# Moving the key normalisation scale in the projection phase from the Vector engine to the Scalar engine, with a new semaphore for it

A Trainium2 kernel in raw Bass, reviewed for correctness before it was run.

## The reference

~~~python
import numpy as np
import jax
import jax.numpy as jnp
def _softmax(x, axis=-1):
    return jax.nn.softmax(x, axis=axis)
def _gelu(x):
    return jax.nn.gelu(x, approximate=True)
def _silu(x):
    return jax.nn.silu(x)
def _sigmoid(x):
    return jax.nn.sigmoid(x)
def _layernorm(x, axis=-1, eps=1e-05):
    m = jnp.mean(x, axis=axis, keepdims=True)
    v = jnp.var(x, axis=axis, keepdims=True)
    return (x - m) / jnp.sqrt(v + eps)
def _scatter_add(tgt, idx, src, axis=0):
    return tgt.at[idx].add(src)
def _segment_sum(src, seg, n):
    return jax.ops.segment_sum(src, seg, n)
kernel_name = 'mk_cond_resid_d2_seqx_r8_217b00'
def setup_inputs(seed: int=0):
    np.random.seed(seed)
    _w = jnp.asarray
    def _rec_inputs():
        import jax
        import jax.numpy as jnp
        _rk = jax.random.key(seed)
        x = -0.0005207 + 1.001 * jax.random.normal(jax.random.fold_in(_rk, 1), (32, 32, 512), jnp.float32)
        _lenS = 32 - jax.random.randint(jax.random.fold_in(_rk, 7), (32,), 0, max(1, 32 // 4) + 1, jnp.int32)
        _lenS2 = 32 - jax.random.randint(jax.random.fold_in(_rk, 8), (32,), 0, max(1, 32 // 4) + 1, jnp.int32)
        itok_Bx16_0_63 = jax.random.randint(jax.random.fold_in(_rk, 11), (32, 16), 0, 64, jnp.int32)
        itok_B_207_1644 = jax.random.randint(jax.random.fold_in(_rk, 12), (32,), 207, 1645, jnp.int32)
        itok_B_0_15 = jax.random.randint(jax.random.fold_in(_rk, 13), (32,), 0, 16, jnp.int32)
        return (x, itok_Bx16_0_63, itok_B_207_1644, itok_B_0_15)
    x, itok_Bx16_0_63, itok_B_207_1644, itok_B_0_15 = _rec_inputs()
    def _L0_cond_setup():
        import jax, jax.numpy as jnp
        import numpy as np
        B, S, HID = (4, 128, 512)
        D, HQ, HK = (128, 32, 8)
        PAGES, PSIZE, NPP = (64, 32, 16)
        THETA = 10000.0
        EPS = 1e-06
        SCALE = 1.0 / float(np.sqrt(D))
        def _rmsnorm(t, w):
            var = jnp.mean(t * t, axis=-1, keepdims=True)
            return t * jax.lax.rsqrt(var + EPS) * w
        def _rope(t, pos):
            inv_freq = 1.0 / THETA ** (jnp.arange(0, D, 2, dtype=jnp.float32) / D)
            freqs = pos[..., None].astype(jnp.float32) * inv_freq
            cos = jnp.cos(freqs)[:, :, None, :]
            sin = jnp.sin(freqs)[:, :, None, :]
            t1, t2 = (t[..., :D // 2], t[..., D // 2:])
            return jnp.concatenate([t1 * cos - t2 * sin, t2 * cos + t1 * sin], axis=-1)
        key = jax.random.key(seed)
        ks = jax.random.split(key, 10)
        x = jax.random.normal(ks[0], (B, S, HID), jnp.float32)
        Wq = jax.random.normal(ks[1], (HQ * D, HID), jnp.float32) * 0.02
        Wk = jax.random.normal(ks[2], (HK * D, HID), jnp.float32) * 0.02
        Wv = jax.random.normal(ks[3], (HK * D, HID), jnp.float32) * 0.02
        Wo = jax.random.normal(ks[4], (HID, HQ * D), jnp.float32) * 0.02
        q_norm_w = jax.random.uniform(ks[5], (D,), jnp.float32)
        k_norm_w = jax.random.uniform(ks[6], (D,), jnp.float32)
        k_cache = jax.random.normal(ks[7], (PAGES, PSIZE, HK, D), jnp.float32)
        v_cache = jax.random.normal(ks[8], (PAGES, PSIZE, HK, D), jnp.float32)
        block_table = jnp.arange(B * NPP, dtype=jnp.int32).reshape(B, NPP)
        cache_seqlens = jax.random.randint(ks[9], (B,), 0, 475).astype(jnp.int32)
        return dict(x=x, Wq=Wq, Wk=Wk, Wv=Wv, Wo=Wo, q_norm_w=q_norm_w, k_norm_w=k_norm_w, k_cache=k_cache, v_cache=v_cache, block_table=block_table, cache_seqlens=cache_seqlens)
    _L0_cond_all = _L0_cond_setup()
    _L0_cond_in = {k: v for k, v in _L0_cond_all.items() if k in ('Wq', 'Wk', 'Wv', 'Wo', 'q_norm_w', 'k_norm_w', 'k_cache', 'v_cache')}
    del _L0_cond_all
    def _L1_cond_setup():
        import jax, jax.numpy as jnp
        import numpy as np
        B, C, T = (64, 32, 512)
        S, D = (16, 32)
        key = jax.random.key(seed)
        k1, k2, k3 = jax.random.split(key, 3)
        x = jax.random.normal(k1, (B, C, T), dtype=jnp.float32)
        condition = jax.random.randint(k2, (B,), 0, S, dtype=jnp.int64)
        bound = float(np.sqrt(6.0 / C))
        weights = jax.random.uniform(k3, (S, C, D), dtype=jnp.float32, minval=-bound, maxval=bound)
        return {'x': x, 'condition': condition, 'weights': weights}
    _L1_cond_all = _L1_cond_setup()
    _L1_cond_in = {k: v for k, v in _L1_cond_all.items() if k in ('weights',)}
    del _L1_cond_all
    return {'x': x, 'itok_Bx16_0_63': itok_Bx16_0_63, 'itok_B_207_1644': itok_B_207_1644, 'itok_B_0_15': itok_B_0_15, 'L0_cond_Wq': _L0_cond_in['Wq'], 'L0_cond_Wk': _L0_cond_in['Wk'], 'L0_cond_Wv': _L0_cond_in['Wv'], 'L0_cond_Wo': _L0_cond_in['Wo'], 'L0_cond_q_norm_w': _L0_cond_in['q_norm_w'], 'L0_cond_k_norm_w': _L0_cond_in['k_norm_w'], 'L0_cond_k_cache': _L0_cond_in['k_cache'], 'L0_cond_v_cache': _L0_cond_in['v_cache'], 'L1_cond_weights': _L1_cond_in['weights']}
def reference(x, itok_Bx16_0_63, itok_B_207_1644, itok_B_0_15, L0_cond_Wq, L0_cond_Wk, L0_cond_Wv, L0_cond_Wo, L0_cond_q_norm_w, L0_cond_k_norm_w, L0_cond_k_cache, L0_cond_v_cache, L1_cond_weights):
    import jax
    import jax.numpy as jnp
    def _L0_cond_ref(x, Wq, Wk, Wv, Wo, q_norm_w, k_norm_w, k_cache, v_cache, block_table, cache_seqlens):
        import jax, jax.numpy as jnp
        import numpy as np
        B, S, HID = (4, 128, 512)
        D, HQ, HK = (128, 32, 8)
        PAGES, PSIZE, NPP = (64, 32, 16)
        THETA = 10000.0
        EPS = 1e-06
        SCALE = 1.0 / float(np.sqrt(D))
        def _rmsnorm(t, w):
            var = jnp.mean(t * t, axis=-1, keepdims=True)
            return t * jax.lax.rsqrt(var + EPS) * w
        def _rope(t, pos):
            inv_freq = 1.0 / THETA ** (jnp.arange(0, D, 2, dtype=jnp.float32) / D)
            freqs = pos[..., None].astype(jnp.float32) * inv_freq
            cos = jnp.cos(freqs)[:, :, None, :]
            sin = jnp.sin(freqs)[:, :, None, :]
            t1, t2 = (t[..., :D // 2], t[..., D // 2:])
            return jnp.concatenate([t1 * cos - t2 * sin, t2 * cos + t1 * sin], axis=-1)
        bsz, seqlen, _ = x.shape
        q = jnp.einsum('bsd,ed->bse', x, Wq).reshape(bsz, seqlen, HQ, D)
        k = jnp.einsum('bsd,ed->bse', x, Wk).reshape(bsz, seqlen, HK, D)
        v = jnp.einsum('bsd,ed->bse', x, Wv).reshape(bsz, seqlen, HK, D)
        q = _rmsnorm(q, q_norm_w)
        k = _rmsnorm(k, k_norm_w)
        pos = cache_seqlens[:, None] + jnp.arange(seqlen)[None, :]
        q = _rope(q, pos)
        k = _rope(k, pos)
        L = NPP * PSIZE
        kc = k_cache[block_table].reshape(bsz, L, HK, D)
        vc = v_cache[block_table].reshape(bsz, L, HK, D)
        k_all = jnp.concatenate([kc, k], axis=1)
        v_all = jnp.concatenate([vc, v], axis=1)
        valid_c = jnp.arange(L)[None, :] < cache_seqlens[:, None]
        valid = jnp.concatenate([valid_c, jnp.ones((bsz, seqlen), dtype=bool)], axis=1)
        rep = HQ // HK
        k_all = jnp.repeat(k_all, rep, axis=2)
        v_all = jnp.repeat(v_all, rep, axis=2)
        scores = jnp.einsum('bqhd,bkhd->bhqk', q, k_all) * SCALE
        scores = jnp.where(valid[:, None, None, :], scores, -1e+30)
        probs = jax.nn.softmax(scores, axis=-1)
        o = jnp.einsum('bhqk,bkhd->bqhd', probs, v_all)
        o = o.reshape(bsz, seqlen, HQ * D)
        return jnp.einsum('bse,de->bsd', o, Wo)
    def _L1_cond_ref(x, condition, weights):
        import jax, jax.numpy as jnp
        import numpy as np
        B, C, T = (64, 32, 512)
        S, D = (16, 32)
        W = weights[condition]
        return jnp.einsum('bct,bcd->bdt', x, W)
    x = x + _L0_cond_ref(x, L0_cond_Wq, L0_cond_Wk, L0_cond_Wv, L0_cond_Wo, L0_cond_q_norm_w, L0_cond_k_norm_w, L0_cond_k_cache, L0_cond_v_cache, itok_Bx16_0_63, itok_B_207_1644)
    x = x + _L1_cond_ref(x, itok_B_0_15, L1_cond_weights)
    return x
_drawn_inputs = setup_inputs
def setup_inputs(seed=0):
    import zlib
    import numpy as np
    out = dict(_drawn_inputs(seed))
    spreads = {}
    factors = {'L0_cond_Wk': 8.0,
     'L0_cond_Wv': 8.0,
     'L0_cond_k_norm_w': 8.0,
     'L0_cond_k_cache': 4.297,
     'L0_cond_v_cache': 3.16}
    for name, (base, spread) in spreads.items():
        noise = np.random.default_rng([zlib.crc32(name.encode()), seed]).standard_normal(out[name].shape)
        drawn = base * np.exp(spread * noise) if base else spread * noise
        out[name] = jnp.asarray(drawn.astype(out[name].dtype))
    for name, factor in factors.items():
        out[name] = (out[name] * factor).astype(out[name].dtype)
    return out
~~~

## The kernel before

This version passed the check below.

Parts that the change does not touch are left out, as marked.

~~~python
from contextlib import ExitStack
import numpy as np
import concourse.bass as bass
from concourse import mybir
F32 = mybir.dt.float32
F32R = mybir.dt.float32r
I32 = mybir.dt.int32
ALU = mybir.AluOpType
ACT = mybir.ActivationFunctionType
AX = mybir.AxisListType
P = 128
B, S, HID = 32, 32, 512
D, HQ, HK = 128, 32, 8
R = HQ // HK
PAGES, PSIZE, NPP = 64, 32, 16
CACHED = NPP * PSIZE
KEYS = CACHED + S
HALF = KEYS // 2
NPG = NPP + 1
PLACES = NPP + 2
TOK = B * S
TILES = TOK // P
BT = P // S
KC = HID // P
NC_ = 512
CHUNKS = 2 * HK * D // NC_ + HQ * D // NC_
EPS = 1e-6
SCALE = 1.0 / float(np.sqrt(D))
MASKED = -1e30
UNITS = B * HK
KEPT = 2
HI_AT = (1, 3, 4, 5)
LO_AT = (2, 4, 5, 6)
GATHER_LAG = 6
GATHER_AT = (1, 3, 5, 6)
ATTN_IN = 16 * (3 + BT)
VCH = CACHED // P
TRIP = 16
MAGIC = 1.5 * 2.0 ** 23
# ... lines 40 to 42 left out
class Unit:
    def __init__(self, base, j):
        self.base, self.j = base, j
    def back(self, n):
        return Unit(self.base, self.j - n)
    def n(self, plus=0):
        return self.base + (self.j + plus)
    def static(self):
        return isinstance(self.base, int)
    def within(self, end):
        return not self.static() or 0 <= self.n() < end
    def slot(self, k):
        return self.j % k
def wait(eng, sem, value):
    if not isinstance(value, int) or value > 0:
        eng.wait_ge(sem, value)
def waits(eng, passed, pairs):
# ... lines 60 to 62 left out
class Scope:
    def __init__(self, nc):
        self.nc, self.ctx = nc, ExitStack()
    def sb(self, name, shape, dt=F32):
        return self.ctx.enter_context(self.nc.sbuf_tensor(name, shape, dt))
    def ps(self, name, shape, dt=F32):
        return self.ctx.enter_context(self.nc.psum_tensor(name, shape, dt))
    def sem(self, name):
        return self.ctx.enter_context(self.nc.semaphore(name))
# ... lines 72 to 109 left out
def page_numbers(nc, table, b):
    return nc.values_load_multi_w_load_instructions(table[0:1, bass.ds(b * NPP, NPP)], engines=(mybir.EngineType.SP,),
                                                    min_val=0, max_val=PAGES - 1,
                                                    skip_runtime_bounds_check_because="a page number is below PAGES, and the DMA that uses it is checked")[1]
def gather_values(nc, sh, v_c, par, chunks):
    for c in chunks:
# ... lines 116 to 123 left out
def load_fresh_v(nc, sh, v_f, par, b):
    src = v_f[bass.ds(b, 1)].rearrange("o s (k e d) -> s e (o k) d", e=2, d=D)
    for odd in range(2):
        nc.sync.dma_start(sh.v_fresh[odd * S:(odd + 1) * S, par, :, :], src[:, odd, :, :]).then_inc(sh.vf_in[par], 16)
def heads4(ap):
    return ap.rearrange("p (h d) -> p h d", d=D)
def project(nc, sh, xT, w_all, seq_tile, seq, inv_freq, sidx, q_w, k_w, pages, page_of_chunk, kT, v_c, iota, ident_d, kq_f, v_f):
    s = Scope(nc)
    sb, sem = s.sb, s.sem
    with s.ctx:
# ... lines 134 to 139 left out
        TD, TH = TILES * D, TILES * D // 2
# ... lines 141 to 151 left out
        ang = part(k1, 0, TH, [TILES], "td")
        turn = part(k1, TH, TH, [TILES], "td")
        sin_t = part(k1, 2 * TH, TH, [TILES], "td")
        cos_t = part(k1, 3 * TH, TH, [TILES], "td")
        rope_c = part(v1, 0, 2 * TD, [2, TILES], "qtd")
        rope_s = part(v1, 2 * TD, 2 * TD, [2, TILES], "qtd")
        sq = part(spare, 0, 2 * NC_, [2], "sn")
        raw = part(spare, 2 * NC_, 2 * NC_, [2], "sn")
        m1 = part(spare, 4 * NC_, 2 * NC_, [2], "sn")
        m2 = part(spare, 6 * NC_, 2 * NC_, [2], "sn")
        rp = part(spare, 8 * NC_, 4 * NC_, [4], "sn")
        outb = part(spare, 12 * NC_, 4 * NC_, [4], "sn")
        page_f = sb("page_f", [P, B * VCH])
        ss = sb("ss", [P, 2, 4])
        ms = sb("ms", [P, 2, 4])
        k_rs = sb("k_rs", [P, 2, 4])
        q_rs = sh.q_rs
        minus_half = sb("minus_half", [P, 4])
        QP = [s.ps(f"QP{i}", [P, NC_]) for i in range(4)]
        TP = [s.ps(f"TP{i}", [P, NC_]) for i in range(4)]
        x_in, w0_in = [sem(f"x_in{k}") for k in range(KC)], [sem(f"w0_in{k}") for k in range(KC)]
        small_in, ident_in, page_cast = sem("small_in"), sem("ident_in"), sem("page_cast")
        w_in = [sem("w_in0"), sem("w_in1")]
        x_hi_done, x_split = sem("x_hi_done"), sem("x_split")
        w0_hi_done, w0_split = sem("w0_hi_done"), sem("w0_split")
        w_hi_done, w_split = sem("w_hi_done"), sem("w_split")
        tab, trig = sem("tab"), sem("trig")
        mm_done, qp_read, m1_done = sem("mm_done"), sem("qp_read"), sem("m1_done")
        sq_done = sem("sq_done")
        ss_done, ms_done, rs_done = sem("ss_done"), sem("ms_done"), sem("rs_done")
        m2_done, add_done, rp_done = sem("m2_done"), sem("add_done"), sem("rp_done")
        t_done, t_evac = sem("t_done"), sem("t_evac")
        out_sent = sh.kqv_sent
        const_set, table_step = sem("const_set"), sem("table_step")
        KU = 2 * TILES
        NU = CHUNKS * TILES
        def kind(u):
            if not u.static():
                return "q"
            return "v" if u.n() < KU else "k" if u.n() < 2 * KU else "q"
        def turned(u):
            return u.n(-KU)
        def run(eng, step, lag):
            pairs = NU // TRIP
            for pair in range(2):
                for j in range(TRIP):
                    step(Unit(pair * TRIP, j))
            with eng.Fori(2, pairs - 1) as pair:
                for j in range(TRIP):
                    step(Unit(pair * TRIP, j))
            for j in range(TRIP + lag):
                step(Unit((pairs - 1) * TRIP, j))
        block = s.ctx.enter_context(nc.Block())
        @block.sync
        def _(sp):
            for k in range(KC):
                sp.dma_start(x_raw[:, k, :], xT[:, k, :]).then_inc(x_in[k], 16)
                sp.dma_start(w_raw[:, 0, k, :], w_all[0][:, k, :]).then_inc(w0_in[k], 16)
            for bl in range(BT):
                src = seq_tile[bl * TILES:(bl + 1) * TILES].partition_broadcast(S)
                sp.dma_start(pos_i[bl * S:(bl + 1) * S, :], src).then_inc(small_in, 16)
# ... lines 213 to 224 left out
            def early_pages(u):
                b, n = (u.n() - TRIP) // 8, u.j % 8 * 2
                if n == 0:
                    if b == 0:
                        sp.wait_ge(sh.attn_in, ATTN_IN)
                        sp.wait_ge(x_split, KC)
                    else:
                        sp.wait_ge(tab, 2)
                    early_page[:] = page_numbers(nc, sh.table, b)
                for i in (n, n + 1):
                    sp.dma_start(sh.k_raw[:, b, 1 + i, :], kT[bass.ds(early_page[i], 1)].rearrange("o d c -> d (o c)")).then_inc(sh.k_in[b], 16)
            def step(u):
                if u.static() and TRIP <= u.n() < 2 * TRIP:
                    early_pages(u)
                if u.slot(TILES) == 2 and (not u.static() or u.n() // TILES + 2 < CHUNKS):
                    chunk = Unit(u.base // TILES, u.j // TILES)
                    slot = (u.j // TILES) % 2
                    if chunk.static() and chunk.n() == 0:
                        sp.wait_ge(w0_split, KC)
                    wait(sp, w_split, chunk.n())
                    sp.dma_start(w_raw[:, slot, :, :], w_all[bass.ds(chunk.n(2), 1)].rearrange("o p k n -> p (o k) n")).then_inc(w_in[slot], 16)
                v = u.back(2)
                if not v.within(NU):
                    return
                o = v.slot(4)
                wait(sp, t_evac, v.n(1))
                tile = v.j % TILES
                if kind(v) == "v":
                    chunk = v.n() // TILES
                    dst = v_f[tile * P:(tile + 1) * P, chunk * NC_:(chunk + 1) * NC_]
                    src = outb[:, o, :]
                else:
                    col = (v.base // TILES + (v.j // TILES - 2)) * P
                    dst = kq_f[tile * BT:(tile + 1) * BT, :, bass.ds(col, P)].rearrange("b d c -> d b c")
                    src = outb[:, o, :].rearrange("p (b c) -> p b c", b=BT)
                sp.dma_start(dst, src).then_inc(out_sent[o], 16)
                if v.static() and v.n() == NU - TILES + 3:
                    sp.wait_ge(out_sent[0], 16 * ((NU - TILES) // 4 + 1))
                    for b in range(2):
                        load_fresh(nc, sh, kq_f, b, b)
# ... lines 265 to 267 left out
        def _(pe):
            for k in range(KC):
                def products(x, w, **flags):
                    for t in range(4):
                        mm = nc.tensor.matmul(QP[t][:, :], x[:, k, t * P:(t + 1) * P], w[:, 0, k, :], **flags)
                        if flags["stop"]:
                            mm.then_inc(mm_done, 1)
                pe.wait_ge(x_hi_done, k + 1)
                pe.wait_ge(w0_hi_done, k + 1)
                products(x_hi, w_hi, start=k == 0, stop=False)
                pe.wait_ge(x_split, k + 1)
                products(x_lo, w_hi, start=False, stop=False)
                pe.wait_ge(w0_split, k + 1)
                products(x_hi, w_lo, start=False, stop=k == KC - 1)
            def step(u):
                if u.within(NU) and not (u.static() and u.n() < 4):
                    if u.slot(TILES) == 0:
                        wait(pe, w_split, u.base // TILES + u.j // TILES)
                    wait(pe, qp_read, u.n(-3))
                    tile, slot = u.j % TILES, (u.j // TILES) % 2
                    cols = slice(tile * P, (tile + 1) * P)
                    bank = QP[u.slot(4)]
                    for k in range(KC):
                        nc.tensor.matmul(bank[:, :], x_hi[:, k, cols], w_hi[:, slot, k, :], start=(k == 0), stop=False)
                        nc.tensor.matmul(bank[:, :], x_hi[:, k, cols], w_lo[:, slot, k, :], start=False, stop=False)
                        mm = nc.tensor.matmul(bank[:, :], x_lo[:, k, cols], w_hi[:, slot, k, :], start=False, stop=(k == KC - 1))
                    mm.then_inc(mm_done, 1)
                v = u.back(2)
                if v.within(NU) and kind(v) != "v":
                    if v.static() and v.n() == KU:
                        pe.wait_ge(ident_in, 16)
                    wait(pe, rp_done, turned(v) + 1)
                    wait(pe, t_evac, v.n(-3))
                    for h in range(4):
                        tr = nc.tensor.transpose(TP[v.slot(4)][:, h * P:(h + 1) * P], rp[:, v.slot(4), h * D:(h + 1) * D], ident[:, :])
                    tr.then_inc(t_done, 1)
            run(pe, step, 2)
        @block.scalar
        def _(act):
            for k in range(KC):
                act.wait_ge(x_in[k], 16)
                nc.scalar.copy(x_hi[:, k, :], x_raw[:, k, :]).then_inc(x_hi_done, 1)
                act.wait_ge(w0_in[k], 16)
                nc.scalar.copy(w_hi[:, 0, k, :], w_raw[:, 0, k, :]).then_inc(w0_hi_done, 1)
            def step(u):
                if u.static() and u.n() == 4:
                    act.wait_ge(tab, 1)
                    nc.scalar.activation(sin_t, sin_t, ACT.Sin).then_inc(trig, 1)
                    nc.scalar.activation(cos_t, cos_t, ACT.Sin).then_inc(trig, 1)
                if u.within(NU):
                    bank = QP[u.slot(4)]
                    wait(act, mm_done, u.n(1))
                    if kind(u) == "v":
                        o = u.slot(4)
                        wait(act, out_sent[o], u.n(-o) * 4)
                        nc.scalar.copy(outb[:, o, :], bank[:, :]).then_inc(qp_read, 1)
                    else:
                        wait(act, ss_done, turned(u) - 1)
                        nc.scalar.activation(sq[:, u.slot(2), :], bank[:, :], ACT.Square).then_inc(sq_done, 1)
                        wait(act, m1_done, turned(u) - 1)
                        wait(act, m2_done, turned(u) - 1)
                        nc.scalar.copy(raw[:, u.slot(2), :], bank[:, :]).then_inc(qp_read, 1)
                v = u.back(2)
                if v.within(NU):
                    if kind(v) == "v":
                        wait(act, qp_read, v.n(1))
                        act.sem_inc(t_evac, 1)
                    else:
                        o = v.slot(4)
                        wait(act, t_done, turned(v) + 1)
                        wait(act, out_sent[o], v.n(-o) * 4)
                        dst = outb[:, o, :].rearrange("p (b r s) -> p r b s", b=BT, r=4)
                        src = TP[v.slot(4)][:, :].rearrange("p (r b s) -> p r b s", b=BT, r=4)
                        nc.scalar.copy(dst, src).then_inc(t_evac, 1)
                nxt, tile = Unit(u.base // TILES, u.j // TILES + 1), u.j % TILES
                if tile in HI_AT and (not nxt.static() or nxt.n() < CHUNKS):
                    slot, k = nxt.j % 2, HI_AT.index(tile)
                    if k == 0:
                        wait(act, w_in[slot], (nxt.base // 2 + (nxt.j // 2 + slot)) * 16)
                    nc.scalar.copy(w_hi[:, slot, k, :], w_raw[:, slot, k, :]).then_inc(w_hi_done, 1)
            run(act, step, 2)
        @block.gpsimd
        def _(pool):
            nc.gpsimd.memset(minus_half[:, :], -0.5).then_inc(const_set, 1)
            pool.wait_ge(const_set, 1)
            def step(u):
                if kind(u) == "v":
                    return
                n, p2, qk = turned(u), u.slot(2), int(kind(u) == "k")
                tile = u.j % TILES
                wait(pool, qp_read, u.n(1))
                wait(pool, rp_done, n - 1)
                r, o = heads4(raw[:, p2, :]), heads4(m2[:, p2, :])
                for half in range(2):
                    a, c = half * 64, (1 - half) * 64
                    tt = nc.gpsimd.tensor_tensor(o[:, :, a:a + 64], r[:, :, c:c + 64],
                                                 rope_s[:, qk, tile:tile + 1, a:a + 64].to_broadcast([P, 4, 64]), ALU.mult)
                tt.then_inc(m2_done, 1)
                wait(pool, ms_done, n + 1)
                if qk:
                    rs = k_rs[:, p2, :]
                else:
                    rs = q_rs[:, tile, bass.ds((u.base // TILES + (u.j // TILES - 4)) * 4, 4)]
                nc.gpsimd.tensor_tensor(rs, ms[:, p2, :], minus_half[:, :], ALU.pow).then_inc(rs_done, 1)
            pool.wait_ge(sh.rows_done, 1)
            place_rows(nc, sh, 0, 0)
            pool.wait_ge(sh.row_set, 1)
            pool.wait_ge(tab, 2)
            gather_values(nc, sh, v_c, 0, range(VCH))
            run(pool, step, 0)
        @block.vector
        def _(dve):
            link = [0]
            def then(ins):
                link[0] += 1
                ins.then_inc(table_step, 1)
                dve.wait_ge(table_step, link[0])
            for k in range(KC):
                dve.wait_ge(x_hi_done, k + 1)
                nc.vector.tensor_tensor(x_lo[:, k, :], x_raw[:, k, :], x_hi[:, k, :].bitcast(F32), ALU.subtract).then_inc(x_split, 1)
                dve.wait_ge(w0_hi_done, k + 1)
                nc.vector.tensor_tensor(w_lo[:, 0, k, :], w_raw[:, 0, k, :], w_hi[:, 0, k, :].bitcast(F32), ALU.subtract).then_inc(w0_split, 1)
            dve.wait_ge(small_in, 16 * (BT + 4))
            then(nc.vector.tensor_copy(pos_f[:, :], pos_i[:, :]))
            then(nc.vector.tensor_scalar(pos_f[:, :], pos_f[:, :], sh.slot_of_p[:, :], None, ALU.add))
            then(nc.vector.tensor_tensor(ang[:, :, :], pos_f[:, :].unsqueeze(2).to_broadcast([P, TILES, D // 2]),
                                         inv[:, :].unsqueeze(1).to_broadcast([P, TILES, D // 2]), ALU.mult))
            for t, off in ((sin_t, 0.0), (cos_t, 0.25)):
                then(nc.vector.tensor_scalar(turn[:, :, :], ang[:, :, :], 1 / (2 * np.pi), off, ALU.mult, ALU.add))
                then(nc.vector.tensor_scalar(turn[:, :, :], turn[:, :, :], MAGIC, MAGIC, ALU.add, ALU.subtract))
                then(nc.vector.scalar_tensor_tensor(t[:, :, :], turn[:, :, :], -PI2_A, ang[:, :, :], ALU.mult, ALU.add))
                then(nc.vector.scalar_tensor_tensor(t[:, :, :], turn[:, :, :], -PI2_B, t[:, :, :], ALU.mult, ALU.add))
                then(nc.vector.scalar_tensor_tensor(t[:, :, :], turn[:, :, :], -PI2_C, t[:, :, :], ALU.mult, ALU.add))
                if off:
                    then(nc.vector.tensor_scalar(t[:, :, :], t[:, :, :], float(np.pi / 2), None, ALU.add))
                then(nc.vector.tensor_scalar(t[:, :, :], t[:, :, :], 3.1415925, -3.1415925, ALU.min, ALU.max))
            nc.vector.memset(ms[:, :, :], 0.0).then_inc(tab, 1)
            dve.wait_ge(sh.attn_in, ATTN_IN)
            nc.vector.tensor_scalar(page_f[:, :], sh.page_i[:, :], float(PSIZE), sh.slot_of_p[:, :], ALU.mult, ALU.add).then_inc(page_cast, 1)
            dve.wait_ge(page_cast, 1)
            nc.vector.tensor_copy(sh.v_row[:, :], page_f[:, :]).then_inc(sh.rows_done, 1)
            def rope_tables():
                dve.wait_ge(trig, 2)
                for qk in range(2):
                    w1 = wb[:, qk:qk + 1, 0:64].to_broadcast([P, TILES, 64])
                    w2 = wb[:, qk:qk + 1, 64:128].to_broadcast([P, TILES, 64])
                    nc.vector.tensor_tensor(rope_c[:, qk, :, 0:64], cos_t[:, :, :], w1, ALU.mult)
                    nc.vector.tensor_tensor(rope_c[:, qk, :, 64:128], cos_t[:, :, :], w2, ALU.mult)
                    nc.vector.scalar_tensor_tensor(rope_s[:, qk, :, 0:64], sin_t[:, :, :], -1.0, w2, ALU.mult, ALU.mult)
                    last = nc.vector.tensor_tensor(rope_s[:, qk, :, 64:128], sin_t[:, :, :], w1, ALU.mult)
                last.then_inc(tab, 1)
                dve.wait_ge(tab, 2)
            def step(u):
                if u.static() and u.n() == 6:
                    rope_tables()
                p2, tile = u.slot(2), u.j % TILES
                nxt = Unit(u.base // TILES, u.j // TILES + 1)
                if tile in LO_AT and (not nxt.static() or nxt.n() < CHUNKS):
                    slot, k = nxt.j % 2, LO_AT.index(tile)
                    wait(dve, w_hi_done, nxt.n(-1) * KC + (k + 1))
                    ins = nc.vector.tensor_tensor(w_lo[:, slot, k, :], w_raw[:, slot, k, :], w_hi[:, slot, k, :].bitcast(F32), ALU.subtract)
                    if k == KC - 1:
                        ins.then_inc(w_split, 1)
                if kind(u) == "v":
                    return
                n, qk = turned(u), int(kind(u) == "k")
                wait(dve, sq_done, n + 1)
                wait(dve, rs_done, n - 1)
                nc.vector.reduce_sum(ss[:, p2, :], heads4(sq[:, p2, :]), AX.X).then_inc(ss_done, 1)
                wait(dve, ss_done, n + 1)
                nc.vector.tensor_scalar(ms[:, p2, :], ss[:, p2, :], 1.0 / D, EPS, ALU.mult, ALU.add).then_inc(ms_done, 1)
                wait(dve, qp_read, u.n(1))
                wait(dve, rp_done, n - 1)
                nc.vector.tensor_tensor(heads4(m1[:, p2, :]), heads4(raw[:, p2, :]),
                                        rope_c[:, qk, tile:tile + 1, :].to_broadcast([P, 4, D]), ALU.mult).then_inc(m1_done, 1)
                wait(dve, m2_done, n + 1)
                wait(dve, m1_done, n + 1)
                wait(dve, t_done, n - 3)
                if qk:
                    nc.vector.tensor_tensor(m1[:, p2, :], m1[:, p2, :], m2[:, p2, :], ALU.add).then_inc(add_done, 1)
                    wait(dve, add_done, n + 1)
                    wait(dve, rs_done, n + 1)
                    nc.vector.tensor_tensor(heads4(rp[:, u.slot(4), :]), heads4(m1[:, p2, :]),
                                            k_rs[:, p2, :].unsqueeze(2).to_broadcast([P, 4, D]), ALU.mult).then_inc(rp_done, 1)
                else:
                    nc.vector.tensor_tensor(rp[:, u.slot(4), :], m1[:, p2, :], m2[:, p2, :], ALU.add).then_inc(rp_done, 1)
            run(dve, step, 0)
def attend(nc, sh, late, kT, v_c, kq_f, v_f, o_f, woT):
    s = Scope(nc)
    sb, sem = s.sb, s.sem
    with s.ctx:
        NS = 4
        k_raw, v_raw, ident, q_scale = sh.k_raw, sh.v_raw, sh.ident, sh.q_scale
        k_in, v_in = sh.k_in, sh.v_in
        v_fresh, q_raw = sh.v_fresh, sh.q_raw
        k_hi = sb("k_hi", [P, NS, KEYS], F32R)
        k_lo = sb("k_lo", [P, NS, KEYS], F32R)
        q_hi = sb("q_hi", [P, NS, P], F32R)
        q_lo = sb("q_lo", [P, NS, P], F32R)
        seq_f = sb("seq_f", [P, B])
        mask = sb("mask", [P, S + KEYS])
        score = sb("score", [P, 2, KEYS])
        prob = sb("prob", [P, NS, KEYS])
        pn = sb("pn", [P, NS, KEYS])
        top_s = sb("top_s", [P, NS])
        nbias = sb("nbias", [P, NS])
        total = sb("total", [P, NS])
        rtotal = sb("rtotal", [P, NS])
        pT = sb("pT", [P, 2, CACHED])
        pT_fresh = sb("pT_fresh", [2 * S, 2, P])
        o_out = late.o_out
        SP_ = [s.ps(f"scores{i}", [P, 2, 512]) for i in range(2)]
        TPa = s.ps("probsT", [P, 5 * P + 384])
        OP = s.ps("outT", [P, 2, 512])
        seq_cast, mask_zero = sem("seq_cast"), sem("mask_zero")
        pool_passed, dve_passed = sem("pool_passed"), sem("dve_passed")
# ... lines 484 to 533 left out
        @block.tensor
        def _(pe):
            def step(u):
                if u.within(UNITS):
                    p2, p4 = u.slot(2), u.slot(NS)
                    wait(pe, klo_done, u.n(1))
                    wait(pe, khi_done, u.n(1))
                    wait(pe, qlo_done, u.n(1))
                    wait(pe, max_done, u.n(-1))
                    for half in range(2):
                        ks = slice(half * HALF, (half + 1) * HALF)
                        out = SP_[p2][:, half, 0:HALF]
                        nc.tensor.matmul(out, q_hi[:, p4, :], k_hi[:, p4, ks], start=True, stop=False)
                        nc.tensor.matmul(out, q_hi[:, p4, :], k_lo[:, p4, ks], start=False, stop=False)
                        mm = nc.tensor.matmul(out, q_lo[:, p4, :], k_hi[:, p4, ks], start=False, stop=True)
                    mm.then_inc(s_done, 1)
                v = u.back(3)
                if v.within(UNITS):
                    wait(pe, pn_done, v.n(1))
                    wait(pe, pt_evac, v.n())
                    at = v.slot(2) * S
                    for c in range(4):
# ... lines 556 to 560 left out
                    tr.then_inc(pt_done, 1)
                w = u.back(4)
                if w.within(UNITS):
                    par, h = (w.j // HK) % 2, w.j % HK
                    hd = slice(h * D, (h + 1) * D)
                    if h == 0:
                        wait(pe, v_in[par], trips(w) * (16 * VCH))
                        wait(pe, vf_in[par], trips(w) * 32)
                    wait(pe, pt_evac, w.n(1))
                    wait(pe, o_evac, w.n(-1))
                    out = OP[:, w.slot(2), 0:P]
                    for c in range(4):
                        nc.tensor.matmul(out, v_raw[:, par, c, hd], pT[:, w.slot(2), c * P:(c + 1) * P], start=(c == 0), stop=False)
                    wait(pe, fresh_evac, w.n(2 - w.slot(2)))
                    rows = slice(w.slot(2) * S, (w.slot(2) + 1) * S)
                    nc.tensor.matmul(out, v_fresh[rows, par, h // 2, :], pT_fresh[rows, (w.j // 2) % 2, :], start=False, stop=True).then_inc(pv_done, 1)
            run(pe, step, 4)
        @block.scalar
        def _(act):
            def step(u):
                v = u.back(3)
                if v.within(UNITS):
                    wait(act, pt_done, v.n(1))
                    if v.slot(2) == 1:
# ... lines 585 to 587 left out
                    nc.scalar.copy(pT[:, v.slot(2), :], TPa[:, 0:4 * P]).then_inc(pt_evac, 1)
                if u.within(UNITS):
                    wait(act, bias_done, u.n(1))
                    wait(act, pn_done, u.n(-3))
                    nc.scalar.activation(prob[:, u.slot(NS), :], score[:, u.slot(2), :], ACT.Exp,
                                         bias=nbias[:, u.slot(NS):u.slot(NS) + 1], scale=q_scale[:, bass.ds(u.n(), 1)],
                                         accum_out=total[:, u.slot(NS):u.slot(NS) + 1]).then_inc(exp_done, 1)
                w = u.back(4)
                if w.within(UNITS):
                    par, h = (w.j // HK) % 2, w.j % HK
                    if h == KEPT:
                        wait(act, o_sent[par], trips(w, 0) * 16)
                    wait(act, pv_done, w.n(1))
                    if w.static() and w.n() == 0:
                        for o in range(4):
                            act.wait_ge(sh.kqv_sent[o], 16 * CHUNKS * TILES // 4)
                    if h < KEPT:
                        dst = sh.o_raw[:, h, bass.ds(batch(w), 1), :].rearrange("p o c -> p (o c)")
                    else:
                        dst = o_out[:, par, (h - KEPT) * P:(h - KEPT + 1) * P]
                    nc.scalar.copy(dst, OP[:, w.slot(2), 0:P]).then_inc(o_evac, 1)
            run(act, step, 4)
        @block.gpsimd
        def _(pool):
            def step(u):
                if u.within(UNITS):
                    par, h, p4 = (u.j // HK) % 2, u.j % HK, u.slot(NS)
                    landed = [(k_in[par], trips(u) * (16 * PLACES))] if h == 0 else []
                    waits(pool, pool_passed, landed + [(s_done, u.n(-3)), (klo_done, u.n(-3))])
                    nc.gpsimd.tensor_scalar(k_hi[:, p4, :].rearrange("p (n c) -> p n c", c=PSIZE),
                                            k_raw[:, par, places(h), h * PSIZE:(h + 1) * PSIZE], 1.0, 1.0, ALU.mult, ALU.mult).then_inc(khi_done, 1)
                x = u.back(GATHER_LAG)
                if x.within(UNITS - HK) and x.j % HK in (0,) + GATHER_AT:
                    h, par = x.j % HK, (x.j // HK + 1) % 2
                    b = batch(x) + 1
                    if h == 0:
                        wait(pool, pv_done, x.n())
                        place_rows(nc, sh, b, par)
                    else:
                        waits(pool, pool_passed, [(sh.row_set, b + 1), (pv_done, x.n(-h))])
                        gather_values(nc, sh, v_c, par, (GATHER_AT.index(h),))
                v = u.back(4)
                if v.within(UNITS):
                    waits(pool, pool_passed, [(rec_done, v.n(1)), (pt_done, v.n(-2))])
                    nc.gpsimd.tensor_scalar(pn[:, v.slot(NS), :], prob[:, v.slot(NS), :], rtotal[:, v.slot(NS):v.slot(NS) + 1], 1.0,
                                            ALU.mult, ALU.mult).then_inc(pn_done, 1)
            run(pool, step, 4, straight_end=True)
        @block.vector
        def _(dve):
# ... lines 637 to 642 left out
            def move_scales():
                qs = q_scale[:, :].rearrange("p (t b k) -> p t b k", b=BT, k=HK)
                qr = sh.q_rs[:, :, :].rearrange("p t (k r) -> p t k r", r=R)
                for bl in range(BT):
                    for r in range(R):
                        last = nc.vector.tensor_scalar(qs[r * S:(r + 1) * S, :, bl, :], qr[bl * S:(bl + 1) * S, :, :, r], SCALE, None, ALU.mult)
                last.then_inc(scale_moved, 1)
                dve.wait_ge(scale_moved, 1)
                nc.vector.tensor_scalar(sh.q_nscale[:, :], q_scale[:, :], -1.0, None, ALU.mult).then_inc(scale_moved, 1)
                dve.wait_ge(scale_moved, 2)
            def split_first_weight():
# ... lines 654 to 657 left out
            def step(u):
                if u.static() and u.n() == 1:
                    move_scales()
                if u.static() and u.n() == UNITS + 2:
                    split_first_weight()
                if u.within(UNITS):
                    par, h, p4 = (u.j // HK) % 2, u.j % HK, u.slot(NS)
                    if h == 0:
# ... lines 666 to 673 left out
                    nc.vector.tensor_tensor(q_lo[:, p4, :], q_raw[:, par, h * P:(h + 1) * P], q_hi[:, p4, :].bitcast(F32), ALU.subtract).then_inc(qlo_done, 1)
                v = u.back(2)
                if v.within(UNITS):
                    par, h, p4 = (v.j // HK) % 2, v.j % HK, v.slot(NS)
                    if h == 0:
                        wait(dve, max_done, v.n())
                        nc.vector.tensor_scalar(mask[:, S:S + CACHED], sh.key[:, :], seq_f[:, bass.ds(batch(v), 1)], MASKED,
                                                ALU.is_ge, ALU.mult).then_inc(mask_done, 1)
                    masked = [(mask_done, batch(v) + 1)] if h == 0 else []
                    waits(dve, dve_passed, masked + [(s_done, v.n(1)), (exp_done, v.n(-1))])
# ... lines 684 to 692 left out
                if v.within(UNITS):
                    p4 = v.slot(NS)
                    wait(dve, max_done, v.n(1))
                    nc.vector.tensor_tensor(nbias[:, p4:p4 + 1], top_s[:, p4:p4 + 1], sh.q_nscale[:, bass.ds(v.n(), 1)], ALU.mult).then_inc(bias_done, 1)
            run(dve, step, 3)
            dve.wait_ge(o_evac, UNITS - HK + 1)
# ... lines 699 to 703 left out
def finish(nc, sh, late, x_tok, woT, cond, mix, o_f, out):
    s = Scope(nc)
    sb, sem = s.sb, s.sem
    with s.ctx:
# ... lines 708 to 716 left out
        Y = [s.ps(f"Y{i}", [P, HID]) for i in range(TILES)]
# ... lines 718 to 753 left out
        @block.gpsimd
        def _(pool):
            nc.gpsimd.memset(blocks[:, :, :], 0.0).then_inc(zeroed, 1)
        @block.vector
        def _(dve):
            def step(u):
# ... lines 760 to 767 left out
                hi, lo = (t[p2].rearrange("p (b s) -> p b s", s=S) for t in (o_hi, o_lo))
                nc.vector.tensor_copy(w_hi[p2][:, :], w_raw[:, par, r, :]).then_inc(whi_done, 1)
                nc.vector.tensor_copy(hi, src).then_inc(ohi_done, 1)
                wait(dve, whi_done, u.n())
# ... lines 772 to 776 left out
            for t in range(TILES + 2):
                if t < TILES:
                    dve.wait_ge(tile_done, (HQ - 1) * TILES + t + 1)
                    nc.vector.tensor_tensor(x_sb[:, t, :], x_sb[:, t, :], Y[t][:, :], ALU.add).then_inc(res_done, 1)
                if t >= 2:
                    dve.wait_ge(mix_done, t - 1)
                    nc.vector.tensor_tensor(y_sb[:, t - 2, :], x_sb[:, t - 2, :], Y[t - 2][:, :], ALU.add).then_inc(y_done, 1)
        @block.tensor
        def _(pe):
            def step(u):
                p2 = u.slot(2)
                first = u.static() and u.n() == 0
                wait(pe, parts_done, u.n())
                for t in range(TILES):
                    cols = slice(t * P, (t + 1) * P)
                    nc.tensor.matmul(Y[t][:, :], o_hi[p2][:, cols], w_hi[p2][:, :], start=first, stop=False, skip_group_check=True)
                    nc.tensor.matmul(Y[t][:, :], o_hi[p2][:, cols], w_lo[p2][:, :], start=False, stop=False, skip_group_check=True)
                    nc.tensor.matmul(Y[t][:, :], o_lo[p2][:, cols], w_hi[p2][:, :], start=False, stop=True, skip_group_check=True).then_inc(tile_done, 1)
            run(pe, step)
            pe.wait_ge(mix_in, 16 * B)
            for t in range(TILES):
                pe.wait_ge(res_done, t + 1)
                nc.tensor.matmul(Y[t][:, :], blocks[:, t, :], x_sb[:, t, :], start=True, stop=True).then_inc(mix_done, 1)
def program(nc, xT, x_tok, w_all, woT, seq, seq_tile, pages, page_of_chunk, cond, q_w, k_w, kT, v_c, mix, inv_freq, sidx, iota, eye, out):
    kq_f = nc.dram_tensor("kq_fresh", [B, D, HK * S + HK * P], F32).ap()
    v_f = nc.dram_tensor("v_fresh_all", [B, S, HK * D], F32).ap()
    o_f = nc.dram_tensor("heads_out", [B, D, (HK - KEPT) * P], F32).ap()
# ... lines 804 to 810 left out
def kernel(**inputs):
# ... lines 812 to 839 left out
    args = [nc.dram_tensor(f"in_{k}", v.shape, mybir.dt.from_np(v.dtype), kind="ExternalInput").ap() for k, v in arrays.items()]
    out = nc.dram_tensor("out_y", [TOK, HID], F32, kind="ExternalOutput").ap()
# ... lines 842 to 845 left out
~~~

## The change

The projection phase normalises each key row by multiplying the rotated row by its reciprocal RMS. This version relieves the Vector engine of that multiply: VectorE writes the plain sum `m1 + m2` into `rp` for keys and queries alike. ScalarE then scales each of the four heads of a key row in place, with `k_rs` as the per-partition scale, one unit behind its own evacuation of the projection banks. A semaphore `k_scaled` tells TensorE when the row may be transposed and Pool when a `k_rs` slot may be overwritten.

~~~diff
--- before.py
+++ after.py
@@ -178,9 +178,9 @@
         tab, trig = sem("tab"), sem("trig")
         mm_done, qp_read, m1_done = sem("mm_done"), sem("qp_read"), sem("m1_done")
         sq_done = sem("sq_done")
         ss_done, ms_done, rs_done = sem("ss_done"), sem("ms_done"), sem("rs_done")
-        m2_done, add_done, rp_done = sem("m2_done"), sem("add_done"), sem("rp_done")
+        m2_done, rp_done, k_scaled = sem("m2_done"), sem("rp_done"), sem("k_scaled")
         t_done, t_evac = sem("t_done"), sem("t_evac")
         out_sent = sh.kqv_sent
         const_set, table_step = sem("const_set"), sem("table_step")
         KU = 2 * TILES
@@ -295,9 +295,13 @@
                 v = u.back(2)
                 if v.within(NU) and kind(v) != "v":
                     if v.static() and v.n() == KU:
                         pe.wait_ge(ident_in, 16)
-                    wait(pe, rp_done, turned(v) + 1)
+                    if kind(v) == "q":
+                        wait(pe, k_scaled, KU)
+                        wait(pe, rp_done, turned(v) + 1)
+                    else:
+                        wait(pe, k_scaled, turned(v) + 1)
                     wait(pe, t_evac, v.n(-3))
                     for h in range(4):
                         tr = nc.tensor.transpose(TP[v.slot(4)][:, h * P:(h + 1) * P], rp[:, v.slot(4), h * D:(h + 1) * D], ident[:, :])
                     tr.then_inc(t_done, 1)
@@ -326,8 +330,18 @@
                         nc.scalar.activation(sq[:, u.slot(2), :], bank[:, :], ACT.Square).then_inc(sq_done, 1)
                         wait(act, m1_done, turned(u) - 1)
                         wait(act, m2_done, turned(u) - 1)
                         nc.scalar.copy(raw[:, u.slot(2), :], bank[:, :]).then_inc(qp_read, 1)
+                last_k = u.static() and u.n() == 2 * KU - 1
+                for z in (u.back(1), u)[:1 + last_k]:
+                    if not z.static() or not z.within(NU) or kind(z) != "k":
+                        continue
+                    wait(act, rp_done, turned(z) + 1)
+                    wait(act, rs_done, turned(z) + 1)
+                    for h in range(4):
+                        row = rp[:, z.slot(4), h * D:(h + 1) * D]
+                        ins = nc.scalar.activation(row, row, ACT.Copy, scale=k_rs[:, z.slot(2), h:h + 1])
+                    ins.then_inc(k_scaled, 1)
                 v = u.back(2)
                 if v.within(NU):
                     if kind(v) == "v":
                         wait(act, qp_read, v.n(1))
@@ -365,8 +379,9 @@
                 tt.then_inc(m2_done, 1)
                 wait(pool, ms_done, n + 1)
                 if qk:
                     rs = k_rs[:, p2, :]
+                    wait(pool, k_scaled, n - 1)
                 else:
                     rs = q_rs[:, tile, bass.ds((u.base // TILES + (u.j // TILES - 4)) * 4, 4)]
                 nc.gpsimd.tensor_tensor(rs, ms[:, p2, :], minus_half[:, :], ALU.pow).then_inc(rs_done, 1)
             pool.wait_ge(sh.rows_done, 1)
@@ -442,16 +457,9 @@
                                         rope_c[:, qk, tile:tile + 1, :].to_broadcast([P, 4, D]), ALU.mult).then_inc(m1_done, 1)
                 wait(dve, m2_done, n + 1)
                 wait(dve, m1_done, n + 1)
                 wait(dve, t_done, n - 3)
-                if qk:
-                    nc.vector.tensor_tensor(m1[:, p2, :], m1[:, p2, :], m2[:, p2, :], ALU.add).then_inc(add_done, 1)
-                    wait(dve, add_done, n + 1)
-                    wait(dve, rs_done, n + 1)
-                    nc.vector.tensor_tensor(heads4(rp[:, u.slot(4), :]), heads4(m1[:, p2, :]),
-                                            k_rs[:, p2, :].unsqueeze(2).to_broadcast([P, 4, D]), ALU.mult).then_inc(rp_done, 1)
-                else:
-                    nc.vector.tensor_tensor(rp[:, u.slot(4), :], m1[:, p2, :], m2[:, p2, :], ALU.add).then_inc(rp_done, 1)
+                nc.vector.tensor_tensor(rp[:, u.slot(4), :], m1[:, p2, :], m2[:, p2, :], ALU.add).then_inc(rp_done, 1)
             run(dve, step, 0)
 def attend(nc, sh, late, kT, v_c, kq_f, v_f, o_f, woT):
     s = Scope(nc)
     sb, sem = s.sb, s.sem
~~~

## The check

The check is the build for the chip, then a run in the instruction-level simulator with its race detector on. The run must end, and the outputs must be finite and agree with the reference within bounds. The ways it can end:

A. it passes
B. a data race: two accesses to the same memory (SBUF, PSUM or DRAM) that nothing orders, a PSUM bank conflict among them
C. a semaphore race: a wait that different increments can meet, or an increment or clear that is not ordered with a wait and can change what the wait sees
D. deadlock or hang: instructions wait on each other for ever, whether the build finds the cycle, the simulator stops, or the run times out
E. NaN or inf turns up in an output or on the way
F. wrong values: finite, but they differ from the reference by more than the check allows
G. a read of memory that was never written or still holds another tile's data, or an access out of bounds
H. the build refuses the kernel: no space, an operand or instruction that the hardware rules do not allow, or a check of the builder such as low-precision accumulation
I. the chip stops the program with an error

## The review, before the run

Numbers used: `TILES` = 8, `KU` = 16, `CHUNKS` = 12, `NU` = 96. Units 0–15 are v, 16–31 are k and 32–95 are q. Pairs 0 and 1 are static, units 32–79 run in `Fori`, and the last pair is static again.

**Increments of `k_scaled`.** ScalarE takes `z = u.back(1)`, and also `u` itself when `u.n() == 31`. At u = 16, z is 15, a v unit, and is skipped. Steps 17 to 31 scale units 16 to 30, and step 31 then scales 31. In the loop z is not static, and in the last pair it is a q unit. The total is exactly 16, so `wait(pe, k_scaled, KU)` is reachable. Only ScalarE increments the semaphore, in order.

**Loop boundary (least trust).** Units 30 and 31 reach the transpose inside the first `Fori` trip, where `kind(v)` says "q" because the base is a register. Waiting on `rp_done` alone would let TensorE read unscaled keys. The q branch also waits for `k_scaled` ≥ 16, which covers both units. Their scaling is issued in step 31, before ScalarE enters the loop. Slots agree: `(-2) % 4` = 30 % 4 = 2.

**`rp`.**
- VectorE writes it, ScalarE rewrites it after `wait(act, rp_done, turned(z) + 1)`, and TensorE reads it after `k_scaled`.
- VectorE reuses a slot after `wait(dve, t_done, n - 3)`, that is, after the transposes of unit n−4, which themselves followed its scaling. The first q units (n = 16 to 19) displace k units in the same order.
- Only the last of four activations increments. ScalarE is a strict FIFO (the Trainium skill, "PSUM — Partial Sum Buffer"), and the kernel already relies on last-instruction increments in `rope_tables` and in Pool's two `m2` halves.

**`k_rs`.** Pool writes slot p2 after `wait(pool, k_scaled, n - 1)`, so unit n−2, the last reader of that slot, is finished. ScalarE reads after `rs_done` ≥ turned(z)+1. Query units write `q_rs` instead.

**`m1`, `m2`, `ms`, `ss`.** The next writers of `m1` and `m2` wait `rp_done` ≥ n−1, and `rp_done` now marks the add that reads both. `ms` is protected by VectorE's unchanged `rs_done` n−1. Dropping VectorE's wait on `rs_done` n+1 is safe because it no longer reads `k_rs`.

**Deadlock.**
- ScalarE at step u now blocks on VectorE and Pool finishing u−1. VectorE's step u−1 needs ScalarE's Square and raw copy of u−1, and `t_done` up to unit u−5. TensorE does that transpose at step u−3, after the scaling at ScalarE step u−4.
- VectorE's weight split at tiles 2, 4, 5, 6 needs ScalarE's high halves from tiles 1, 3, 4, 5, one step earlier and already issued.
- At step 31 ScalarE waits for unit 31 itself. VectorE needs `sq_done` 16 and `qp_read` 32, both issued earlier in that step, plus `t_done` 12. Tile 7 has no weight split. Pool needs `k_scaled` 14, reached at ScalarE step 30.
- ScalarE step 31 then waits `t_done` 14. TensorE step 31 needs `k_scaled` 14, already there.
- TensorE step 32 issues its matmuls before it waits for `k_scaled` 16, so `mm_done` 33 is not held back. No cycle remains.
- Pool's gather prologue depends on `rows_done`, `row_set` and `tab`, none of which needs a late ScalarE step.

**Operands and build.** `k_rs[:, z.slot(2), h:h + 1]` is an fp32 [P, 1] scale. The Trainium skill, "ScalarE: Activation LUTs", allows a per-partition scale before the function. Bias stays at its immediate default. In-place activation is already used for `sin_t`. No `add_done` use remains in the visible code. Semaphore count is unchanged.

**Numerics.** (m1 + m2)·k_rs is the same fp32 product as before, and head h uses column h of its own unit's slot. The transpose and PSUM evacuation are untouched.

The residual doubt is a builder or simulator restriction on `ACT.Copy` with a tensor scale.

Chances: A 91%, B 3%, C 0.5%, D 2%, E 0.5%, F 1.5%, G 0.5%, H 1%, I 0%.

Forecast: A

## The result

The version passed the check.

## An earlier try

An earlier version of this change failed with a data race:

~~~text
RaceCondition: Single-core race (core 0)
WRITE(o_raw) without proper synchronization with prior op READ(o_raw) which is PE instruction #453, but this WRITE is only synchronized with PE instructions through #436.
Prior Instruction I-1133 :  PE Matmult wait:S[t_evac]>=R[PE_tmp_1130] out=[dt.float32@TP2_set:[[512, 128], [1, 128]]] in=[dt.float32@ident_set:[[128, 128], [1, 128]], dt.float32@o_raw_set+5120:[[8192, 128], [1, 128]]] start_tensor_calc=True stop_tensor_calc=True is_transpose=True tile_size=(128, 128) tile_position=(0, 0) 
Current Instruction I-2129 : ACT Activation wait:S[rs_done]>=15 out=[dt.float32@o_raw_set+5120:[[8192, 128], [1, 128]]] in=[dt.float32@o_raw_set+5120:[[8192, 128], [1, 128]], 0, dt.float32@k_rs_set:[[8, 128], [1, 1]], 0] func=ActivationFunctionType.Copy 
~~~

From that version to this one:

~~~diff
--- before.py
+++ after.py
@@ -290,19 +290,23 @@
                     for k in range(KC):
                         nc.tensor.matmul(bank[:, :], x_hi[:, k, cols], w_hi[:, slot, k, :], start=(k == 0), stop=False)
                         nc.tensor.matmul(bank[:, :], x_hi[:, k, cols], w_lo[:, slot, k, :], start=False, stop=False)
                         mm = nc.tensor.matmul(bank[:, :], x_lo[:, k, cols], w_hi[:, slot, k, :], start=False, stop=(k == KC - 1))
                     mm.then_inc(mm_done, 1)
                 v = u.back(2)
                 if v.within(NU) and kind(v) != "v":
                     if v.static() and v.n() == KU:
                         pe.wait_ge(ident_in, 16)
-                    wait(pe, rp_done if kind(v) == "q" else k_scaled, turned(v) + 1)
+                    if kind(v) == "q":
+                        wait(pe, k_scaled, KU)
+                        wait(pe, rp_done, turned(v) + 1)
+                    else:
+                        wait(pe, k_scaled, turned(v) + 1)
                     wait(pe, t_evac, v.n(-3))
                     for h in range(4):
                         tr = nc.tensor.transpose(TP[v.slot(4)][:, h * P:(h + 1) * P], rp[:, v.slot(4), h * D:(h + 1) * D], ident[:, :])
                     tr.then_inc(t_done, 1)
             run(pe, step, 2)
         @block.scalar
         def _(act):
             for k in range(KC):
                 act.wait_ge(x_in[k], 16)
@@ -321,20 +325,22 @@
                         o = u.slot(4)
                         wait(act, out_sent[o], u.n(-o) * 4)
                         nc.scalar.copy(outb[:, o, :], bank[:, :]).then_inc(qp_read, 1)
                     else:
                         wait(act, ss_done, turned(u) - 1)
                         nc.scalar.activation(sq[:, u.slot(2), :], bank[:, :], ACT.Square).then_inc(sq_done, 1)
                         wait(act, m1_done, turned(u) - 1)
                         wait(act, m2_done, turned(u) - 1)
                         nc.scalar.copy(raw[:, u.slot(2), :], bank[:, :]).then_inc(qp_read, 1)
-                z = u.back(1)
-                if z.static() and z.within(NU) and kind(z) == "k":
+                last_k = u.static() and u.n() == 2 * KU - 1
+                for z in (u.back(1), u)[:1 + last_k]:
+                    if not z.static() or not z.within(NU) or kind(z) != "k":
+                        continue
                     wait(act, rp_done, turned(z) + 1)
                     wait(act, rs_done, turned(z) + 1)
                     for h in range(4):
                         row = rp[:, z.slot(4), h * D:(h + 1) * D]
                         ins = nc.scalar.activation(row, row, ACT.Copy, scale=k_rs[:, z.slot(2), h:h + 1])
                     ins.then_inc(k_scaled, 1)
                 v = u.back(2)
                 if v.within(NU):
                     if kind(v) == "v":
~~~

## Which parts matter

Each of these was run through the same check:

- the change without its part at lines 299 to 299 (from `wait(pe, rp_done, turned(v) + 1)`) of the kernel before: failed with a data race ("RaceCondition: Single-core race (core 0) / WRITE(o_raw) without proper synchronization with prior op READ(o_raw) which is PE instruction #229, but this WRITE is only synchronized with PE instructions through #216. / Prior Instruction I-850 :  PE Matmult wait:S[t_evac]>=13 out=[dt.float32@TP0_set:[[512, 128], [1, 128]]] in=[dt.float32@ident_set:[[128, 128], [1, 128]], dt.float32@o_raw_set+4096:[[8192, 128], [1, 128]]] start_tensor_calc=True stop_tensor_calc=True is_transpose=True tile_size=(128, 128) tile_position=(0, 0) ")

## Why

The risk lies where the k units end. Units 16 to 31 are k, and all are issued in the two static pairs. The transpose runs two steps behind, so units 30 and 31 are transposed at steps 32 and 33, inside the first `Fori` trip. There `v` has a register base, and `kind` returns "q" through `if not u.static()`.

The earlier try shows what that costs. It chose the semaphore with `rp_done if kind(v) == "q" else k_scaled`, so TensorE took unit 30 after the VectorE sum alone. The race report fits this by count. `rp` starts at 8·512 = 4096, and slot 2 adds 1024, giving the printed +5120. The ScalarE write carries `S[rs_done]>=15`, which is `turned(z) + 1` for unit 30, and 30 % 4 = 2. The TensorE read carries a register-held `t_evac` value, so it belongs to the loop.

In the passing version the q branch first executes `wait(pe, k_scaled, KU)`. It orders all sixteen scalings before any transpose in the loop. For later q units it is already met.

That wait needs the count to reach 16. ScalarE handles `u.back(1)` only when it is static, so at step 32 unit 31 would be skipped. The earlier try would have stopped at 15 increments, with one key unit never scaled; its run ended on the race first. Now `last_k` is true at u = 31, and that step scales units 30 and 31.

Adding the wait without `last_k` would hang by count (not run). TensorE finishes its step-32 matmuls, then waits for 16 before transposing unit 30. ScalarE has issued 15 increments, skips unit 31 at step 32, and then waits there for `t_done` 15, which is that same transpose.

In the static part, `wait(pe, k_scaled, turned(v) + 1)` orders the in-place write before the transpose. The run without the TensorE part failed with a race on `o_raw_set+4096`, slot 0. Its `t_evac` wait of 13 is `v.n(-3)` for unit 16, the first k unit.

Reuse of an `rp` slot still goes through `wait(dve, t_done, n - 3)`. Since the transpose follows the scaling, that wait also keeps VectorE behind ScalarE's rewrite.

ScalarE needs both of its waits. VectorE no longer waits for `rs_done` of its own unit, so `rp_done` says nothing about that unit's `k_rs`; `wait(act, rs_done, turned(z) + 1)` supplies that. A version without it was not run.

Pool's `wait(pool, k_scaled, n - 1)` protects `k_rs`, but its necessity is not settled. ScalarE scales unit u−2 in step u−1, before the Square of unit u. Pool already waits for `ms_done`, which follows that Square through `sq_done` and VectorE. If ScalarE completions are in order, the chain alone reaches the same point. No run removed this wait.

ScalarE's new waits close no cycle. At step u ScalarE waits for the sum of u−1, whose Square and raw copy it issued in the previous step. The exception at step 31 comes after that step's own Square and copy. The values are the same product as before, (m1 + m2)·k_rs, with column h applied to head h.

## On a chip

The pass does not show that moving the multiply saves time on a chip; no timing is shown. The single increment on the last of four activations relies on ScalarE finishing them in order, which the Trainium skill, "PSUM — Partial Sum Buffer", supports by calling that queue strict FIFO, while the four write disjoint heads and so do not depend on each other.

## The review in hindsight

The forecast was right, and the deciding step was the paragraph marked as least trusted. "Units 30 and 31 reach the transpose inside the first `Fori` trip, where `kind(v)` says "q" because the base is a register." The review went on to say that waiting on `rp_done` alone would let TensorE read unscaled keys, which is what the earlier try ran into.

It also counted `k_scaled` to exactly 16 by including the special case at u = 31, so the new wait could be met. It then walked step 31 through VectorE, Pool and TensorE to rule out a cycle, including that TensorE issues the step-32 matmuls before it waits.

One small gap concerns Pool. The review credits `wait(pool, k_scaled, n - 1)` with protecting `k_rs` and does not note that the `sq_done` and `ms_done` chain already leads past the scaling of unit n−2 if ScalarE completions are in order. This does not affect the verdict.

## What to carry to other kernels

When a stage is inserted between a producer and a lagged consumer, find the units whose consumer falls on the other side of a static-to-dynamic loop boundary. A test made on the unit at build time can classify the same unit differently on the two sides, as `kind` did for unit 30 in the earlier try. Check two things there: the consumer waits for the new stage, and the stage itself still runs for the last units, so that its increments reach the awaited total. When a final writer moves to another engine, check that the consumer waits for the new writer's semaphore; leaving the old wait raced at the first k unit.
